# Last-batch scheduling of the gated cross-attention: planned PSUM banks for the score matmuls and a new pacing table for the row-maximum chunks

A Trainium2 kernel in raw Bass, reviewed for correctness before it was run.

## The reference

~~~python
import numpy as np
import jax
import jax.numpy as jnp
def _softmax(x, axis=-1):
    return jax.nn.softmax(x, axis=axis)
def _gelu(x):
    return jax.nn.gelu(x, approximate=True)
def _silu(x):
    return jax.nn.silu(x)
def _sigmoid(x):
    return jax.nn.sigmoid(x)
def _layernorm(x, axis=-1, eps=1e-05):
    m = jnp.mean(x, axis=axis, keepdims=True)
    v = jnp.var(x, axis=axis, keepdims=True)
    return (x - m) / jnp.sqrt(v + eps)
def _scatter_add(tgt, idx, src, axis=0):
    return tgt.at[idx].add(src)
def _segment_sum(src, seg, n):
    return jax.ops.segment_sum(src, seg, n)
kernel_name = 'mk_flamingo_gated_d2_seqx_r4_f535c4'
def setup_inputs(seed: int=0):
    np.random.seed(seed)
    _w = jnp.asarray
    def _rec_inputs():
        import jax
        import jax.numpy as jnp
        _rk = jax.random.key(seed)
        x = -0.0003929 + 0.9999 * jax.random.normal(jax.random.fold_in(_rk, 1), (8, 512, 256), jnp.float32)
        _lenS = 512 - jax.random.randint(jax.random.fold_in(_rk, 7), (8,), 0, max(1, 512 // 4) + 1, jnp.int32)
        _lenS2 = 1601 - jax.random.randint(jax.random.fold_in(_rk, 8), (8,), 0, max(1, 1601 // 4) + 1, jnp.int32)
        _ctx_1024P = jax.random.normal(jax.random.fold_in(_rk, 11), (8, 16, 256), jnp.float32)
        _ctx_1024c = jax.random.dirichlet(jax.random.fold_in(_rk, 511), 0.3 * jnp.ones((16,), jnp.float32), (8, 1601))
        _ctx_1024t = jnp.einsum('bsk,bkd->bsd', _ctx_1024c, _ctx_1024P)
        _ctx_1024t = _ctx_1024t * jax.lax.rsqrt(jnp.mean(jnp.square(_ctx_1024t)) + 1e-12) * 0.953939
        ctx_1024 = 2.81802e-05 + 1.00001 * (_ctx_1024t + 0.3 * jax.random.normal(jax.random.fold_in(_rk, 611), (8, 1601, 256), jnp.float32))
        _validS = jnp.arange(512)[None, :] < _lenS[:, None]
        _validS2 = jnp.arange(1601)[None, :] < _lenS2[:, None]
        _causal = jnp.tril(jnp.ones((512, 512), dtype=bool))
        mask_BxSxS2_ff0 = jnp.where(jnp.ones((8, 512, 1601), dtype=bool), 0.0, -1000000000.0).astype(jnp.float32)
        mask_1x1xSxS2_if1 = jnp.where(jnp.ones((1, 1, 512, 1601), dtype=bool), 1, 0).astype(jnp.int32)
        _g = jax.random.normal(jax.random.fold_in(_rk, 9001), (2, 2), jnp.float32)
        _g = jnp.sign(_g) * jnp.maximum(jnp.abs(_g), 1.0) + (_g == 0) * 1.0
        g_xattn = _g[0]
        g_ffn = _g[1]
        return (x, ctx_1024, mask_BxSxS2_ff0, mask_1x1xSxS2_if1, g_xattn, g_ffn)
    x, ctx_1024, mask_BxSxS2_ff0, mask_1x1xSxS2_if1, g_xattn, g_ffn = _rec_inputs()
    def _L0_xattn_setup():
        import jax, jax.numpy as jnp
        import numpy as np
        B, L, J, D_MODEL, N_HIDDEN = (8, 512, 512, 256, 256)
        key = jax.random.key(seed)
        ks = jax.random.split(key, 6)
        scale = 1.0 / np.sqrt(D_MODEL)
        return {'q': jax.random.normal(ks[0], (B, L, D_MODEL), dtype=jnp.float32), 'k': jax.random.normal(ks[1], (B, J, D_MODEL), dtype=jnp.float32), 'v': jax.random.normal(ks[2], (B, J, D_MODEL), dtype=jnp.float32), 'mask': jnp.zeros((B, L, J), dtype=jnp.float32), 'W_q': jax.random.normal(ks[3], (N_HIDDEN, D_MODEL), dtype=jnp.float32) * scale, 'W_k': jax.random.normal(ks[4], (N_HIDDEN, D_MODEL), dtype=jnp.float32) * scale, 'W_v': jax.random.normal(ks[5], (N_HIDDEN, D_MODEL), dtype=jnp.float32) * scale}
    _L0_xattn_all = _L0_xattn_setup()
    _L0_xattn_in = {k: v for k, v in _L0_xattn_all.items() if k in ('W_q', 'W_k', 'W_v')}
    del _L0_xattn_all
    def _L0_ffn_setup():
        import jax, jax.numpy as jnp
        import numpy as np
        N_HEAD = 16
        N_ACTIVE = 4
        D_MODEL = 256
        D_ATTN = 64
        B = 4
        S = 512
        key = jax.random.key(seed)
        ks = jax.random.split(key, 6)
        sc = 1.0 / np.sqrt(D_MODEL).astype(np.float32)
        return {'x': jax.random.normal(ks[0], (B, S, D_MODEL), jnp.float32), 'Wq': jax.random.normal(ks[1], (D_MODEL, N_HEAD * D_ATTN), jnp.float32) * sc, 'bq': jnp.zeros((N_HEAD * D_ATTN,), jnp.float32), 'Wk': jax.random.normal(ks[2], (D_MODEL, N_HEAD * D_ATTN), jnp.float32) * sc, 'bk': jnp.zeros((N_HEAD * D_ATTN,), jnp.float32), 'Wv': jax.random.normal(ks[3], (D_MODEL, N_HEAD * D_ATTN), jnp.float32) * sc, 'bv': jnp.zeros((N_HEAD * D_ATTN,), jnp.float32), 'Wr': jax.random.normal(ks[4], (D_MODEL, N_HEAD), jnp.float32) * sc, 'br': jnp.zeros((N_HEAD,), jnp.float32), 'Wo': jax.random.normal(ks[5], (N_ACTIVE * D_ATTN, D_MODEL), jnp.float32) * (1.0 / np.sqrt(N_ACTIVE * D_ATTN).astype(np.float32)), 'bo': jnp.zeros((D_MODEL,), jnp.float32)}
    _L0_ffn_all = _L0_ffn_setup()
    _L0_ffn_in = {k: v for k, v in _L0_ffn_all.items() if k in ('Wq', 'bq', 'Wk', 'bk', 'Wv', 'bv', 'Wr', 'br', 'Wo', 'bo')}
    del _L0_ffn_all
    def _L1_xattn_setup():
        import jax, jax.numpy as jnp
        import numpy as np
        D_MODEL = 256
        HEADS = 16
        D_K = D_MODEL // HEADS
        key = jax.random.key(seed)
        ks = jax.random.split(key, 12)
        B, S = (4, 512)
        s = 1.0 / np.sqrt(D_MODEL)
        return {'q': jax.random.normal(ks[0], (B, S, D_MODEL), jnp.float32), 'k': jax.random.normal(ks[1], (B, S, D_MODEL), jnp.float32), 'v': jax.random.normal(ks[2], (B, S, D_MODEL), jnp.float32), 'mask': jnp.ones((1, 1, S, S), jnp.int32), 'w_q': jax.random.normal(ks[3], (D_MODEL, D_MODEL), jnp.float32) * s, 'b_q': jnp.zeros((D_MODEL,), jnp.float32), 'w_k': jax.random.normal(ks[4], (D_MODEL, D_MODEL), jnp.float32) * s, 'b_k': jnp.zeros((D_MODEL,), jnp.float32), 'w_v': jax.random.normal(ks[5], (D_MODEL, D_MODEL), jnp.float32) * s, 'b_v': jnp.zeros((D_MODEL,), jnp.float32), 'w_o': jax.random.normal(ks[6], (D_MODEL, D_MODEL), jnp.float32) * s, 'b_o': jnp.zeros((D_MODEL,), jnp.float32)}
    _L1_xattn_all = _L1_xattn_setup()
    _L1_xattn_in = {k: v for k, v in _L1_xattn_all.items() if k in ('w_q', 'b_q', 'w_k', 'b_k', 'w_v', 'b_v', 'w_o', 'b_o')}
    del _L1_xattn_all
    def _L1_ffn_setup():
        import jax, jax.numpy as jnp
        import numpy as np
        D_MODEL = 256
        MLP_DIM = 1024
        N_EXPERTS = 8
        B, T = (4, 256)
        key = jax.random.key(seed)
        ks = jax.random.split(key, 7)
        scale_in = (1.0 / D_MODEL) ** 0.5
        scale_out = (1.0 / MLP_DIM) ** 0.5
        bound_g = (1.0 / D_MODEL) ** 0.5
        w_gate = jax.random.uniform(ks[0], (D_MODEL, N_EXPERTS), minval=-bound_g, maxval=bound_g, dtype=jnp.float32)
        b_gate = jax.random.uniform(ks[1], (N_EXPERTS,), minval=-bound_g, maxval=bound_g, dtype=jnp.float32)
        W1 = jax.random.uniform(ks[2], (N_EXPERTS, D_MODEL, MLP_DIM), minval=-scale_in, maxval=scale_in, dtype=jnp.float32)
        b1 = jnp.zeros((N_EXPERTS, MLP_DIM), dtype=jnp.float32)
        W2 = jax.random.uniform(ks[3], (N_EXPERTS, MLP_DIM, D_MODEL), minval=-scale_out, maxval=scale_out, dtype=jnp.float32)
        b2 = jnp.zeros((N_EXPERTS, D_MODEL), dtype=jnp.float32)
        x = jax.random.normal(ks[4], (B, T, D_MODEL), dtype=jnp.float32)
        return {'x': x, 'w_gate': w_gate, 'b_gate': b_gate, 'W1': W1, 'b1': b1, 'W2': W2, 'b2': b2}
    _L1_ffn_all = _L1_ffn_setup()
    _L1_ffn_in = {k: v for k, v in _L1_ffn_all.items() if k in ('w_gate', 'b_gate', 'W1', 'b1', 'W2', 'b2')}
    del _L1_ffn_all
    return {'x': x, 'ctx_1024': ctx_1024, 'mask_BxSxS2_ff0': mask_BxSxS2_ff0, 'mask_1x1xSxS2_if1': mask_1x1xSxS2_if1, 'g_xattn': g_xattn, 'g_ffn': g_ffn, 'L0_xattn_W_q': _L0_xattn_in['W_q'], 'L0_xattn_W_k': _L0_xattn_in['W_k'], 'L0_xattn_W_v': _L0_xattn_in['W_v'], 'L0_ffn_Wq': _L0_ffn_in['Wq'], 'L0_ffn_bq': _L0_ffn_in['bq'], 'L0_ffn_Wk': _L0_ffn_in['Wk'], 'L0_ffn_bk': _L0_ffn_in['bk'], 'L0_ffn_Wv': _L0_ffn_in['Wv'], 'L0_ffn_bv': _L0_ffn_in['bv'], 'L0_ffn_Wr': _L0_ffn_in['Wr'], 'L0_ffn_br': _L0_ffn_in['br'], 'L0_ffn_Wo': _L0_ffn_in['Wo'], 'L0_ffn_bo': _L0_ffn_in['bo'], 'L1_xattn_w_q': _L1_xattn_in['w_q'], 'L1_xattn_b_q': _L1_xattn_in['b_q'], 'L1_xattn_w_k': _L1_xattn_in['w_k'], 'L1_xattn_b_k': _L1_xattn_in['b_k'], 'L1_xattn_w_v': _L1_xattn_in['w_v'], 'L1_xattn_b_v': _L1_xattn_in['b_v'], 'L1_xattn_w_o': _L1_xattn_in['w_o'], 'L1_xattn_b_o': _L1_xattn_in['b_o'], 'L1_ffn_w_gate': _L1_ffn_in['w_gate'], 'L1_ffn_b_gate': _L1_ffn_in['b_gate'], 'L1_ffn_W1': _L1_ffn_in['W1'], 'L1_ffn_b1': _L1_ffn_in['b1'], 'L1_ffn_W2': _L1_ffn_in['W2'], 'L1_ffn_b2': _L1_ffn_in['b2']}
def reference(x, ctx_1024, mask_BxSxS2_ff0, mask_1x1xSxS2_if1, g_xattn, g_ffn, L0_xattn_W_q, L0_xattn_W_k, L0_xattn_W_v, L0_ffn_Wq, L0_ffn_bq, L0_ffn_Wk, L0_ffn_bk, L0_ffn_Wv, L0_ffn_bv, L0_ffn_Wr, L0_ffn_br, L0_ffn_Wo, L0_ffn_bo, L1_xattn_w_q, L1_xattn_b_q, L1_xattn_w_k, L1_xattn_b_k, L1_xattn_w_v, L1_xattn_b_v, L1_xattn_w_o, L1_xattn_b_o, L1_ffn_w_gate, L1_ffn_b_gate, L1_ffn_W1, L1_ffn_b1, L1_ffn_W2, L1_ffn_b2):
    import jax
    import jax.numpy as jnp
    def _L0_xattn_ref(q, k, v, mask, W_q, W_k, W_v):
        import jax, jax.numpy as jnp
        import numpy as np
        B, L, J, D_MODEL, N_HIDDEN = (8, 512, 512, 256, 256)
        qp = jnp.einsum('bld,hd->blh', q, W_q)
        kp = jnp.einsum('bjd,hd->bjh', k, W_k)
        vp = jnp.einsum('bjd,hd->bjh', v, W_v)
        scores = jnp.einsum('blh,bjh->blj', qp, kp) / jnp.sqrt(jnp.float32(N_HIDDEN)).astype(qp.dtype)
        scores = scores + mask
        attn = jax.nn.softmax(scores, axis=-1)
        return jnp.einsum('blj,bjh->blh', attn, vp)
    def _L0_ffn_ref(x, Wq, bq, Wk, bk, Wv, bv, Wr, br, Wo, bo):
        import jax, jax.numpy as jnp
        import numpy as np
        N_HEAD = 16
        N_ACTIVE = 4
        D_MODEL = 256
        D_ATTN = 64
        B = 4
        S = 512
        b, s, _ = x.shape
        dist = jax.nn.softmax(jnp.mean(x @ Wr + br, axis=1), axis=-1)
        _, idx = jax.lax.top_k(dist, N_ACTIVE)
        idx = jnp.sort(idx, axis=-1)
        def proj(W, bias):
            return (x @ W + bias).reshape(b, s, N_HEAD, D_ATTN).transpose(0, 2, 1, 3)
        Q = proj(Wq, bq)
        K = proj(Wk, bk)
        V = proj(Wv, bv)
        gather = lambda t: jnp.take_along_axis(t, idx[:, :, None, None], axis=1)
        Qs, Ks, Vs = (gather(Q), gather(K), gather(V))
        scale = 1.0 / jnp.sqrt(jnp.asarray(D_ATTN, x.dtype))
        score = jax.nn.softmax(jnp.einsum('bhqd,bhkd->bhqk', Qs, Ks) * scale, axis=-1)
        O = jnp.einsum('bhqk,bhkd->bhqd', score, Vs)
        O = O.transpose(0, 2, 1, 3).reshape(b, s, N_ACTIVE * D_ATTN)
        return O @ Wo + bo
    def _L1_xattn_ref(q, k, v, mask, w_q, b_q, w_k, b_k, w_v, b_v, w_o, b_o):
        import jax, jax.numpy as jnp
        import numpy as np
        D_MODEL = 256
        HEADS = 16
        D_K = D_MODEL // HEADS
        B, S, _ = q.shape
        def split_heads(x):
            return x.reshape(B, -1, HEADS, D_K).transpose(0, 2, 1, 3)
        query = split_heads(q @ w_q.T + b_q)
        key = split_heads(k @ w_k.T + b_k)
        value = split_heads(v @ w_v.T + b_v)
        scores = jnp.einsum('bhqd,bhkd->bhqk', query, key) / np.sqrt(D_K)
        scores = jnp.where(mask == 0, jnp.float32(-1000000000.0), scores)
        attn = jax.nn.softmax(scores, axis=-1)
        x = jnp.einsum('bhqk,bhkd->bhqd', attn, value)
        x = x.transpose(0, 2, 1, 3).reshape(B, S, D_MODEL)
        return x @ w_o.T + b_o
    def _L1_ffn_ref(x, w_gate, b_gate, W1, b1, W2, b2):
        import jax, jax.numpy as jnp
        import numpy as np
        D_MODEL = 256
        MLP_DIM = 1024
        N_EXPERTS = 8
        B, T = (4, 256)
        b, t, d = x.shape
        x_flat = x.reshape(b * t, d)
        logits = x_flat @ w_gate + b_gate
        probs = jax.nn.softmax(logits, axis=-1)
        route_p = jnp.max(probs, axis=-1)
        route_idx = jnp.argmax(probs, axis=-1)
        h = jnp.einsum('nd,edm->enm', x_flat, W1) + b1[:, None, :]
        h = jax.nn.relu(h)
        y = jnp.einsum('enm,emd->end', h, W2) + b2[:, None, :]
        n = b * t
        out = y[route_idx, jnp.arange(n)] * route_p[:, None]
        return out.reshape(b, t, d)
    x = x + jnp.tanh(g_xattn[0]) * _L0_xattn_ref(_layernorm(x, axis=-1), ctx_1024, ctx_1024, mask_BxSxS2_ff0, L0_xattn_W_q, L0_xattn_W_k, L0_xattn_W_v)
    x = x + jnp.tanh(g_ffn[0]) * _L0_ffn_ref(_layernorm(x, axis=-1), L0_ffn_Wq, L0_ffn_bq, L0_ffn_Wk, L0_ffn_bk, L0_ffn_Wv, L0_ffn_bv, L0_ffn_Wr, L0_ffn_br, L0_ffn_Wo, L0_ffn_bo)
    x = x + jnp.tanh(g_xattn[1]) * _L1_xattn_ref(_layernorm(x, axis=-1), ctx_1024, ctx_1024, mask_1x1xSxS2_if1, L1_xattn_w_q, L1_xattn_b_q, L1_xattn_w_k, L1_xattn_b_k, L1_xattn_w_v, L1_xattn_b_v, L1_xattn_w_o, L1_xattn_b_o)
    x = x + jnp.tanh(g_ffn[1]) * _L1_ffn_ref(_layernorm(x, axis=-1), L1_ffn_w_gate, L1_ffn_b_gate, L1_ffn_W1, L1_ffn_b1, L1_ffn_W2, L1_ffn_b2)
    return x
_drawn_inputs = setup_inputs
def setup_inputs(seed=0):
    import zlib
    import numpy as np
    out = dict(_drawn_inputs(seed))
    spreads = {'g_ffn': (-1.0, 0.6),
     'L0_ffn_bq': (0.0, 0.8),
     'L0_ffn_bk': (0.0, 0.8),
     'L0_ffn_bv': (0.0, 0.1),
     'L0_ffn_br': (0.0, 0.1),
     'L0_ffn_bo': (0.0, 0.1),
     'L1_xattn_b_q': (0.0, 0.449),
     'L1_xattn_b_k': (0.0, 0.8),
     'L1_xattn_b_v': (0.0, 0.1),
     'L1_xattn_b_o': (0.0, 0.1),
     'L1_ffn_b1': (0.0, 0.8),
     'L1_ffn_b2': (0.0, 0.454)}
    factors = {'L1_ffn_b_gate': 6.312}
    for name, (base, spread) in spreads.items():
        noise = np.random.default_rng([zlib.crc32(name.encode()), seed]).standard_normal(out[name].shape)
        drawn = base * np.exp(spread * noise) if base else spread * noise
        out[name] = jnp.asarray(drawn.astype(out[name].dtype))
    for name, factor in factors.items():
        out[name] = (out[name] * factor).astype(out[name].dtype)
    return out
~~~

## The kernel before

This version passed the check below.

Parts that the change does not touch are left out, as marked.

~~~python
from collections import namedtuple
from contextlib import ExitStack
import numpy as np
import concourse.bass as bass
from concourse import mybir
from concourse.bass import IndirectOffsetOnAxis
F32 = mybir.dt.float32
BF16 = mybir.dt.bfloat16
I32 = mybir.dt.int32
U32 = mybir.dt.uint32
ALU = mybir.AluOpType
ACT = mybir.ActivationFunctionType
AX = mybir.AxisListType
B, S, C, D = 8, 512, 1601, 256
P = 128
QT = S // P
KD = D // P
CT = -(-C // P)
CL = C - (CT - 1) * P
EPS = 1e-5
A_CH = [(0, 512), (512, 512), (1024, 512), (1536, C - 1536)]
M_N = C // 4
M_CH = [(0, M_N), (M_N, M_N), (2 * M_N, M_N), (3 * M_N, C - 3 * M_N)]
NCH = 4
HALF = 2 * M_N
HB, DB, ACTIVE = 16, 64, 4
HC, DC = 16, 16
GH = 4
NG = HC // GH
KPART = ((0, 3), (3, 2), (5, 1))
QPART = (0, 0, 0, 1, 1, 2)
NR = len(QPART)
ROWS = NR * DC
STK = ROWS + 3
NSC = GH * QT * NCH
VP = -(-CT // 2)
UN = CT * GH
NU = NG * UN
RING = 8
NE, FF = 8, 1024
FM = FF // P
TOK = B * S
NT = TOK // P
TS = 128
ET = TOK // TS + NE - 1
NH = TS // P
NJ = ET * NH
TE = NT - QT
RW = 2 * D + 16
XB = 4
WB = 6
MASKED = -float(2.0 ** 100)
MB, F0, F1, F2, SB, VB = (0, 1), 2, 3, 4, (5, 6), 7
MB_END = MB + (F0, F1)
MT = (47, 46, 47, 47)
PIECES = ("0001212322232223211111210112221321001111113300000000",
          "0002203232320132102231233322111111031002110100000000",
          "0001001211031002110222133323330021330113312300000000",
          "0000000000032223311121332223311121221122211320000000")
U_O1, U_O2, U_LD, U_XD, U_GATE = (8, 10), (13, 16), 18, (28, 30), 33
U_OA, U_LB, U_XB, U_RL = (29, 32), 34, (41, 44), 50
U_K, U_V = [34 + 4 * i for i in range(8)], [36 + 4 * i for i in range(7)]
U_QB, U_KB, U_VB = (66, 68), (70, 72), (74, 76)
U_LA, U_XA = 68, (77, 80)
U_SB = [79 + 5 * k + 3 * (k >= 4) for k in range(8)]
U_TB = [U_SB[i // 2] + 6 + 2 * (i % 2) for i in range(16)]
U_PVB, U_OB, U_LC = (U_SB[3] + 11, U_SB[7] + 11), (132, 133), 135
U_QG, U_XC, U_QC = (136, 138), (143, 146), (150, 152)
U_S = [141, 144, 147, 149] + [154 + 12 * t + d for t in range(3) for d in (0, 3, 6, 8)]
U_T = [U_S[4 * t + 3] + 4 + 2 * j for t in range(QT) for j in range(4)]
U_PV = [199 + 13 * c // 10 for c in range(2 * CT)]
N_LO = 6
Plan = namedtuple("Plan", "SC OA LB XB RL K V QB KB VB LA XA SB TB PVB OB LC QG XC QC S T PV wrap ctx")
LOOP = Plan(SC=12, OA=U_OA, LB=U_LB, XB=U_XB, RL=U_RL, K=U_K, V=U_V, QB=U_QB, KB=U_KB, VB=U_VB, LA=U_LA, XA=U_XA,
            SB=U_SB, TB=U_TB, PVB=U_PVB, OB=U_OB, LC=U_LC, QG=U_QG, XC=U_XC, QC=U_QC, S=U_S, T=U_T, PV=U_PV,
            wrap=NU, ctx=170)
O_SB = [111 + 3 * k + 3 * (k >= 4) for k in range(8)]
FIRST = Plan(SC=49, OA=(75, 77), LB=79, XB=(86, 88), RL=92, K=[78, 80, 94, 96, 98, 99, 100, 101],
             V=[79, 81, 82, 90, 93, 95, 97], QB=(104, 105), KB=(106, 107), VB=(108, 109), LA=0, XA=(7, 9),
             SB=O_SB, TB=[O_SB[i // 2] + 6 + 2 * (i % 2) for i in range(16)], PVB=(O_SB[3] + 11, O_SB[7] + 11),
             OB=(150, 151), LC=153, QG=(10, 12), XC=(161, 163), QC=(165, 167),
             S=[14, 15, 16, 17, 18, 19, 20, 21, 26, 27, 28, 29, 34, 35, 36, 37],
             T=[22, 23, 24, 25, 30, 31, 32, 33, 38, 39, 40, 41, 43, 44, 45, 46],
             PV=[48 + c for c in range(2 * CT)], wrap=0, ctx=0)
SECOND = FIRST._replace(LA=100, XA=(112, 115), QG=(153, 155),
                        S=[168, 170, 172, 174] + [178 + 10 * t + d for t in range(3) for d in (0, 2, 4, 6)],
                        T=[178 + 10 * t + 2 * j for t in range(QT) for j in range(4)],
                        PV=[216 + c for c in range(sum(u < NU for u in U_PV))], ctx=180)
W_PIECE, W_ROWS = (186, 218), 222
W_END = 226
class Ticks:
    def __init__(self, sem):
        self.sem, self.base, self.n = sem, 0, 0
    def tick(self):
        self.n += 1
        return self.sem, 1
    def now(self):
        return self.base + self.n
HBK = FM * TS // 512
def h_place(j, m):
    return 2 + (HBK * j + m // (FM // HBK)) % 4, m % (FM // HBK) * TS
def rows(c):
    return P if c < CT - 1 else CL
def chunks(g, v):
    upto = [sum(int(d) for d in PIECES[g][:w]) for w in (v, v + 1)]
    return range(*upto)
def chunk(i):
    half, r = i // (NSC // 2), i % (NSC // 2)
    return r // (QT * 2), r // 2 % QT, 2 * half + r % 2
def m_ring(bb, g):
    if bb == 0 and g == 0:
        return MB + SB
    return MB_END if bb == B - 1 and g else MB
def s_bank(v):
    return SB[v % 2]
def ring_a(n, i):
    return (MB + (F0, F1))[i % 4] if n == 0 else (F0, F1)[i % 2]
def turn_a_bank(n, i):
    return (F2, SB[0])[i % 2] if n == 0 else F2
def k_bank(n, u):
    return MB[u % 2] if n == 0 else F0
def v_bank(n, i):
    return SB[i % 2] if n == 0 else F1
def kb_bank(n, m):
    return (MB if n == 0 else (F0, F1))[m]
def vb_bank(n, m):
    return (SB if n == 0 else (F0, F1))[m]
def ring_b(n, i):
    return ((F0, F1), MB)[i // 2 % 2][i % 2] if n == 0 else (F0, F1)[i % 2]
def turn_b_bank(n, i):
    return (F2, SB[0])[i % 2] if n == 0 else F2
def weigh_b_bank(n, p):
    return SB[1] if n == 0 and p == 0 else F2
def norm_a(n):
    return (0, 2)[n] if n < 2 else 4 * n - 3
# ... lines 136 to 139 left out
def norm_d(n):
    return 4 * n + 7 if n < B - 2 else 3 * B + n
def past(engine, signal, n):
    if not isinstance(n, int) or n > 0:
        engine.wait_ge(signal, n)
def flamingo(nc, a):
    ctx_stack = ExitStack()
    with ctx_stack:
        def sem(name):
            return ctx_stack.enter_context(nc.semaphore(name))
        def sb(name, shape, dt):
            return ctx_stack.enter_context(nc.sbuf_tensor(name, shape, dt))
        PS = ctx_stack.enter_context(nc.psum_tensor("PS", [P, 8, 512], F32))
# ... lines 153 to 187 left out
        rsB = sb("rsB", [P, ACTIVE * QT], F32)
        mxC = sb("mxC", [P, GH, QT, NCH], F32)
        nmC = sb("nmC", [P, QT, GH], F32)
        nmr = sb("nmr", [P, QT, GH], F32)
# ... lines 192 to 201 left out
        def carve(region, size):
            at = [0]
            def take(dims, dt, parts=P):
                n = int(np.prod(dims)) * (4 if dt in (F32, I32, U32) else 2)
                words = -(-n // 4)
                ap = region[0:parts, at[0]:at[0] + words]
                at[0] += words
                assert at[0] <= size, (at[0], size)
                if dt is not F32:
                    ap = ap.bitcast(dt)
                if dt in (BF16,) and words * 2 != int(np.prod(dims)):
                    ap = ap[:, 0:int(np.prod(dims))]
                names = "abcd"[:len(dims)]
                if len(dims) > 1:
                    ap = ap.rearrange(f"p ({' '.join(names)}) -> p {' '.join(names)}",
                                      **{k: v for k, v in zip(names, dims)})
                return ap
            return take
        R_AB = 10882
        R = 47536 - 1024 + 1088
# ... lines 222 to 305 left out
        dramK = nc.dram_tensor("dramK", (B, HC, 3 * DC, C), BF16, kind="Internal").ap()
        dramQ = nc.dram_tensor("dramQ", (B, HC, ROWS, S), BF16, kind="Internal").ap()
        dramV = nc.dram_tensor("dramV", (B, P, CT, HC * (DC + 1)), F32, kind="Internal").ap()
        dramR = nc.dram_tensor("dramR", (TOK, RW), F32, kind="Internal").ap()
# ... lines 310 to 347 left out
        NK, NW = 3, 14
        block = ctx_stack.enter_context(nc.Block())
        @block.sync
        def _(sp):
# ... lines 352 to 417 left out
            def attend(b, u):
# ... lines 419 to 433 left out
                if v == 30:
                    if g < NG - 2 and b >= 0:
                        sp.wait_ge(pe_st, NU * b + u - 2)
                        load_k(b, g + 2, 0)
                    elif g >= NG - 2 and n < B:
# ... lines 439 to 679 left out
        def _(act):
# ... lines 681 to 683 left out
            def evac_xT(L, k):
                act.wait_ge(pe_xT, 2 * L + k + 1)
                act.activation(xT[:, k, :], PS[:, F2, :], ACT.Copy).then_inc(a_xT, 1)
            def exp_a(n, t):
                act.wait_ge(v_nmA, QT * n + t + 1)
                act.activation(wA(n, t), wA(n, t), ACT.Exp, bias=nmA[:, t:t + 1],
                               accum_out=rsA[:, t:t + 1]).then_inc(a_expA, 1)
            def evac_pa(n, i):
# ... lines 692 to 694 left out
                if j < 3:
                    act.activation(ptA[:, 4 * j:4 * j + 4, t * P:(t + 1) * P],
                                   PS[:, bank, :].rearrange("p (c q) -> p c q", c=4), ACT.Copy).then_inc(a_ptA, 1)
                else:
                    act.activation(ptA[0:CL, CT - 1, t * P:(t + 1) * P], PS[0:CL, bank, 0:P],
# ... lines 700 to 706 left out
            def exp_b(n, i):
                act.wait_ge(v_nmB, 16 * n + i + 1)
                past(act, pe_tB, 16 * n + i - 3)
                act.activation(pB[i % 4], PS[:, ring_b(n, i), :], ACT.Exp, bias=nmB[:, i:i + 1],
                               accum_out=rsB[:, i:i + 1]).then_inc(a_expB, 1)
            def evac_pb(n, i):
# ... lines 713 to 719 left out
            def evac_qg(n, k):
                act.wait_ge(pe_qg, 2 * n + k + 1)
                act.activation(qgA[:, k, :], PS[:, (F0, F1)[k], :], ACT.Copy).then_inc(a_qg, 1)
            def evac_v(n, i):
                act.wait_ge(pe_vp, VP * n + i + 1)
                past(act, v_stored[i % 2], 16 * ((4, 3)[i % 2] * n + i // 2))
                bank = v_bank(n, i)
                if 2 * i + 1 < CT:
                    out = vs[:, i % 2, :, :, 0:DC]
                    src = PS[:, bank, :].rearrange("p (c h d) -> p c h d", c=2, h=HC)
                else:
                    out = vs[0:CL, i % 2, 0, :, 0:DC]
                    src = PS[0:CL, bank, 0:D].rearrange("p (h d) -> p h d", h=HC)
                act.activation(out, src, ACT.Copy).then_inc(a_vp, 1)
            def give_out(b, u):
                e = b - 1
                for k in range(KD):
                    if u == U_O1[k] + 1:
                        act.wait_ge(pe_aT, 2 * e + k + 1)
                        act.activation(aoT[:, k, :], PS[:, F2, :], ACT.Copy).then_inc(a_aT, 1)
                    if u == U_XD[k] + 1:
                        evac_xT(norm_d(e), k)
                if u == U_GATE + 4:
                    act.wait_ge(v_gd, e + 1)
                    act.activation(lgd[:], lgd[:], ACT.Exp).then_inc(a_ge, 1)
            def prepare(n, u, p):
                for k in range(KD):
                    if u + p.wrap == p.PV[CT * (k + 1) - 1] + 1:
                        act.wait_ge(pe_otA, 2 * n + k + 1)
                        act.activation(otA[:, k, :], PS[:, (F0, F1)[k], :], ACT.Copy).then_inc(a_otA, 1)
                    if u == p.XB[k] + 1:
                        evac_xT(norm_b(n), k)
# ... lines 752 to 764 left out
                if u == p.RL + 2:
                    act.wait_ge(v_rm, n + 1)
                    act.activation(rt[0:1, 2, :], rt[0:1, 1, :], ACT.Exp,
                                   accum_out=rt[0:1, 3, 0:1]).then_inc(a_re, 1)
                for i in range(VP):
# ... lines 770 to 777 left out
                for i in range(16):
                    if u == p.SB[i // 2] + 2 + i % 2:
                        exp_b(n, i)
            def start_next(m, u, p):
# ... lines 782 to 791 left out
                        exp_a(m, t)
            def copy_rows(bb, g):
                act.wait_ge(pe_mT, NG * bb + g + 1)
                act.activation(mrow[:], PS[0:3 * GH, MB[0], 0:S // 2].bitcast(BF16), ACT.Copy).then_inc(a_mrow, 1)
            def evac_o(bb, g):
                act.wait_ge(pe_pv, UN * bb + CT * (g + 1))
                act.activation(oc, PS[:, VB, :], ACT.Copy).then_inc(a_oc, 1)
            def attend(b, u):
                n = b + 1
                g, v = u // UN, u % UN
                if v == MT[g]:
                    if g < NG - 1:
                        copy_rows(b, g + 1)
                    elif n < B:
                        copy_rows(n, 0)
                r = rows(v // GH)
                act.wait_ge(pe_st, NU * b + u + 1)
                past(act, pe_pv, UN * b + (u - RING) // GH + 1)
                act.activation(pr[u % RING][0:r, :], PS[0:r, s_bank(v), :], ACT.Exp).then_inc(a_expC, 1)
                if v == 2 and g:
                    evac_o(b, g - 1)
            for w in range(W_END):
                prepare(0, w, FIRST)
                start_next(0, w, FIRST)
                start_next(1, w, SECOND)
                if w == 41:
                    act.wait_ge(pe_bv, 1)
                    act.activation(ao[:, 0, :], PS[:, VB, 0:D], ACT.Copy).then_inc(a_bv, 1)
                if w == 42:
                    set_gains()
                if w == W_ROWS + 2:
                    copy_rows(0, 0)
            for b in range(B):
                for u in range(NU):
                    attend(b, u)
                    if b >= 1 and u == 2:
                        evac_o(b - 1, NG - 1)
# ... lines 829 to 836 left out
            for j in range(2):
                act.wait_ge(pe_aT, 2 * e + j + 1)
                act.activation(aoT[:, :, 2 * j * P:2 * (j + 1) * P],
                               PS[:, (F2, F0)[j], :].rearrange("p (k q) -> p k q", k=KD), ACT.Copy).then_inc(a_aT, 1)
            for j in range(2):
                act.wait_ge(pe_xT, 2 * LD + j + 1)
                act.activation(xT[:, :, 2 * j * P:2 * (j + 1) * P],
                               PS[:, (F2, F0)[j], :].rearrange("p (k q) -> p k q", k=KD), ACT.Copy).then_inc(a_xT, 1)
            act.wait_ge(v_gd, B)
            act.activation(lgd[:], lgd[:], ACT.Exp).then_inc(a_ge, 1)
            def hidden(j):
                par = j % WB
                act.wait_ge(w1_loaded[par], 32 * (j // WB + 1))
                for m in range(FM):
                    bank, at = h_place(j, m)
                    act.wait_ge(pe_h, HBK * j + m // (FM // HBK) + 1)
                    act.activation(hT[:, m, :], PS[:, bank, at:at + TS], ACT.Relu,
                                   bias=b1[par][:, m:m + 1]).then_inc(a_h, 1)
            for j in range(ET):
                hidden(j)
        @block.tensor
        def _(pe):
            mm, tr = nc.tensor.matmul, nc.tensor.transpose
            FB = (F0, F1)
# ... lines 861 to 870 left out
            def warm(n):
                for _ in range(n):
                    mm(PS[:, SB[0], :].rearrange("p (t q) -> p t q", t=QT), identb[:],
                       identb[:].unsqueeze(1).broadcast_to([P, QT, P]), start=True, stop=True)
            def turn_x(L, k):
                pe.wait_ge(v_xn, 4 * L + 4)
                past(pe, a_xT, 2 * L + k)
                for t in range(QT):
                    last = tr(PS[:, F2, t * P:(t + 1) * P], xn[:, t, k * P:(k + 1) * P], ident[:])
                last.then_inc(pe_xT, 1)
            def project_qg(n, LA, m, piece):
                pe.wait_ge(a_xT, 2 * LA + 2)
                past(pe, v_oB, QT * (n - 1) + 2 * m + 2 if n else 0)
                for k in range(KD):
                    last = mm(PS[:, FB[m], :], gA[:, k, m * P:(m + 1) * P], xT[:, k, :],
# ... lines 886 to 889 left out
            def score_a(n, i, piece):
# ... lines 891 to 896 left out
                else:
                    past(pe, v_ttr, i - 3)
                if n == 1 and i < 2:
                    pe.wait_ge(v_tq, i + 1)
# ... lines 901 to 1062 left out
            def turn_o(e, k):
                if k == 0:
# ... lines 1065 to 1069 left out
                    else:
                        pe.wait_ge(v_lg, B - 1)
                else:
                    pe.wait_ge(a_aT, 2 * e + 1)
# ... lines 1074 to 1097 left out
            def project_v(n, i, piece):
# ... lines 1099 to 1104 left out
                else:
                    pe.wait_ge(a_vp, VP * n + i)
                for c in range(2 * i, min(2 * i + 2, CT)):
                    for k in range(KD):
                        last = mm(PS[0:rows(c), v_bank(n, i), c % 2 * D:(c % 2 + 1) * D],
# ... lines 1110 to 1129 left out
            def prepare(n, u, p, piece=nothing):
# ... lines 1131 to 1139 left out
                for k in range(KD):
# ... lines 1141 to 1143 left out
                    if u == p.XB[k]:
                        if k == 0 and n >= 2:
                            pe.wait_ge(v_lg, n - 1)
                        turn_x(norm_b(n), k)
                        piece()
# ... lines 1149 to 1173 left out
                for k in range(8):
                    if u == p.SB[k]:
                        score_b(n, k)
                        piece()
# ... lines 1178 to 1190 left out
                    if u == p.S[i]:
                        score_a(m, i, piece)
                        piece()
                for i in range(16):
                    if u == p.T[i]:
                        turn_a(m, i)
                        piece()
                if u in p.PV:
                    weigh_a(m, p.PV.index(u))
                    piece()
            def scores_c(bb, g, i, with_mask):
                h, t, j = chunk(i)
                if i == 0:
                    past(pe, a_mrow, NG * bb + g)
                    pe.wait_ge(qs_loaded[(NG * bb + g) % 3], 16 * ((NG * bb + g) // 3 + 1))
                    pe.wait_ge(ks_lo[g % 2], 16 * len(KPART) * (2 * bb + g // 2 + 1))
                if i == NSC // 2:
                    pe.wait_ge(ks_hi[g % 2], 16 * len(KPART) * (2 * bb + g // 2 + 1))
                ring = m_ring(bb, g)
                past(pe, v_mx, NG * NSC * bb + NSC * g + i - len(ring) + 1)
                c0, w = M_CH[j]
                bank = ring[i % len(ring)]
                last = mm(PS[:, bank, 0:w], qs[(NG * bb + g) % 3][0:ROWS, h, t * P:(t + 1) * P],
                          ks[g % 2][0:ROWS, h, c0:c0 + w], start=True, stop=True)
                if with_mask:
                    for c in range(c0 // P, -(-(c0 + w) // P)):
                        lo, hi = max(c0 - c * P, 0), min(c0 + w - c * P, rows(c))
                        last = mm(PS[:, bank, c * P + lo - c0:c * P + hi - c0],
                                  maskT[0:rows(c), c, t * P:(t + 1) * P], identb[0:rows(c), lo:hi],
                                  start=False, stop=True, skip_group_check=True)
                last.then_inc(pe_sC, 1)
            def transpose_m(bb, g):
                pe.wait_ge(v_np, NG * bb + g + 1)
                for t in range(QT):
                    last = tr(PS[0:3 * GH, MB[0], t * P // 2:(t + 1) * P // 2].bitcast(BF16),
                              npt[:, t, :, :].rearrange("p r h -> p (r h)"), identb[:])
                last.then_inc(pe_mT, 1)
            def scores_t(b, g, v, with_mask):
                c, h = v // GH, v % GH
                r, U = rows(c), NU * b + UN * g + v
                if v == 0:
                    pe.wait_ge(m_loaded, 16 * (NG * b + g + 1))
                    pe.wait_ge(ks_hi[g % 2], 16 * len(KPART) * (2 * b + g // 2 + 1))
                past(pe, a_expC, U - 1)
                bank = s_bank(v)
                last = mm(PS[0:r, bank, :], ks[g % 2][0:STK, h, c * P:c * P + r], qs[(NG * b + g) % 3][0:STK, h, :],
                          start=True, stop=not with_mask)
                if with_mask:
                    last = mm(PS[0:r, bank, :], identb[0:r, 0:r], maskT[0:r, c, :], start=False, stop=True)
                last.then_inc(pe_st, 1)
            def values_c(bb, g, c):
                if c == 0:
                    past(pe, v_ao, NG * bb + g)
                if g == 0 and c == 0:
                    pe.wait_ge(vc_lo, 16 * (bb + 1))
                if g == 0 and c == N_LO:
                    pe.wait_ge(vc_hi, 16 * (bb + 1))
                pe.wait_ge(a_expC, NU * bb + UN * g + GH * (c + 1))
                r = rows(c)
                for h in range(GH):
                    last = mm(PS[32 * h:32 * h + DC + 1, VB, :], vc[0:r, c, g * GH + h, :],
                              pr[(UN * g + GH * c + h) % RING][0:r, :], start=c == 0, stop=c == CT - 1)
                last.then_inc(pe_pv, 1)
            def transpose_o(bb, g):
                pe.wait_ge(a_oc, NG * bb + g + 1)
                for t in range(QT):
                    last = tr(PS[:, VB, t * P:(t + 1) * P], oc[:, t * P:(t + 1) * P], ident[:])
                last.then_inc(pe_oT, 1)
            def ahead_of(b, u):
                g, v = u // UN, u % UN
                if g < NG - 1:
                    return (b, g + 1, chunks(g, v)) if 0 <= b < B else (b, g + 1, ())
                return (b + 1, 0, chunks(g, v)) if 0 <= b + 1 < B else (b + 1, 0, ())
            def step(b, u, with_mask):
                g, v = u // UN, u % UN
                nb, ng, ahead = ahead_of(b, u)
                if v == MT[g] and 0 <= nb < B:
                    transpose_m(nb, ng)
                if 0 <= b < B:
                    scores_t(b, g, v, with_mask)
                todo = iter(ahead)
                def piece():
                    for i in todo:
                        scores_c(nb, ng, i, with_mask)
                        break
                piece()
                if 0 <= b < B:
                    if v == 2 and g:
                        values_c(b, g - 1, CT - 1)
                    if v == 4 and g:
                        transpose_o(b, g - 1)
# ... lines 1282 to 1294 left out
                if b == B - 1 and u == 163:
                    pe.wait_ge(v_oh, 1)
                    ohf = oh[:, 0:TE, :].rearrange("p t e -> p (t e)")
                    mm(PS[:, F2, 0:TE * NE], lt, ohf, start=True, stop=True).then_inc(pe_rank, 1)
                    mm(PS[:, F2, TE * NE:2 * TE * NE], onesD, ohf, start=True, stop=True).then_inc(pe_rank, 1)
                for i in todo:
                    scores_c(nb, ng, i, with_mask)
# ... lines 1302 to 1326 left out
            def attend(with_mask):
                for w in range(W_PIECE[0], W_END):
                    open_step(w, with_mask)
                for b in range(B):
                    for u in range(NU):
                        step(b, u, with_mask)
            for w in range(W_PIECE[0]):
# ... lines 1334 to 1344 left out
            for j in range(2):
                if j == 0:
                    pe.wait_ge(v_half, 1)
                    pe.wait_ge(v_lg, B - 1)
                else:
                    pe.wait_ge(v_ao, NG * B)
                for k in range(KD):
                    for i in range(2):
                        last = tr(PS[:, (F2, F0)[j], (2 * k + i) * P:(2 * k + i + 1) * P],
                                  ao[:, 2 * j + i, k * P:(k + 1) * P], ident[:])
                last.then_inc(pe_aT, 1)
            for j in range(2):
                pe.wait_ge(a_aT, 2 * e + j + 1)
                for i in range(2):
                    for k in range(KD):
                        last = mm(PS[:, (F1, MB[0])[j], i * D:(i + 1) * D], aoT[:, k, (2 * j + i) * P:(2 * j + i + 1) * P],
                                  woC[:, k, :], start=k == 0, stop=k == KD - 1)
                last.then_inc(pe_oC, 1)
# ... lines 1363 to 1437 left out
        def _(dve):
# ... lines 1439 to 1480 left out
            def add_mask(n, i):
# ... lines 1482 to 1494 left out
                if i % 4 == 3:
                    dve.wait_ge(v_ttr, 16 * n + i + 1)
                    v.tensor_reduce(nmA[:, t:t + 1], mxA, AX.X, ALU.max, negate=True).then_inc(v_nmA, 1)
            def scale_a(n):
                dve.wait_ge(a_expA, QT * n + QT)
# ... lines 1500 to 1511 left out
            def route_1(n):
# ... lines 1513 to 1515 left out
                dve.wait_ge(v_self, own.now())
                v.tensor_reduce(rt[0:1, 3, 1:2], lrow, AX.X, ALU.max).then_inc(*own.tick())
                dve.wait_ge(v_self, own.now())
                v.tensor_scalar(drow, lrow, rt[0:1, 3, 1:2], None, ALU.subtract).then_inc(v_rm, 1)
# ... lines 1520 to 1573 left out
            def gate_1(e):
                bank = F1 if e == B - 1 else F2
                dve.wait_ge(pe_gate, e + 1)
                v.tensor_tensor(lg[:], PS[:, bank, 0:QT * NE].rearrange("p (t e) -> p t e", t=QT),
                                bgD[:].unsqueeze(1).broadcast_to([P, QT, NE]), ALU.add).then_inc(v_lg, 1)
                dve.wait_ge(v_lg, e + 1)
                dve.nop(nofuse=True)
                for t in range(QT):
# ... lines 1582 to 1589 left out
            def gate_2(e):
                dve.wait_ge(a_ge, e + 1)
                v.tensor_reduce(ssum[:], lgd[:], AX.X, ALU.add).then_inc(*own.tick())
                dve.wait_ge(v_self, own.now())
                v.reciprocal(rw[:], ssum[:]).then_inc(*own.tick())
# ... lines 1595 to 1624 left out
            def prepare(n, u, p, piece):
# ... lines 1626 to 1646 left out
                if u == p.XB[1] + 2:
                    dve.wait_ge(a_xT, 2 * norm_b(n) + 2)
                    v.tensor_reduce(msum, xT, AX.X, ALU.add).then_inc(v_ms, 1)
                if u == p.RL + 1:
                    route_1(n)
# ... lines 1652 to 1659 left out
                for m in range(2):
                    if u == p.QB[m] + 1:
                        dve.wait_ge(pe_qB, 2 * n + m + 1)
                        v.tensor_scalar(qB[:, m, :], PS[:, (F0, F1)[m], :], bs[:, m, 0:1], 1.0 / 8.0,
                                        ALU.add, ALU.mult).then_inc(v_qB, 1)
                    if u == p.PVB[m] + 2:
# ... lines 1666 to 1670 left out
                    if u == p.QC[m] + 1:
                        dve.wait_ge(pe_qC, 2 * n + m + 1)
                        v.tensor_scalar(tq[:, m, :], PS[:, (F0, F1)[m], :], bqC[:, m:m + 1], 0.25,
                                        ALU.add, ALU.mult).then_inc(v_tq, 1)
                    if u == p.QC[m] + 3:
# ... lines 1676 to 1683 left out
                for i in range(16):
                    if u == p.SB[i // 2] + 1 + i % 2:
                        max_b(n, i)
                        piece()
                    if u == p.SB[i // 2] + 4 + i % 2:
                        normalise(n, i)
                        piece()
# ... lines 1691 to 1704 left out
                if w == 0:
                    dve.wait_ge(ld["x"], 16 * (m + 1))
                if w in (0, 1):
                    ln_stats(xin, (2 * w, 2 * w + 1))
                    piece()
                if w == 2:
                    ln_aggr()
                    piece()
                if w in (5, 6):
                    ln_norm(norm_a(m), xin, (2 * w - 10, 2 * w - 9))
                    piece()
                for i in range(16):
                    if u == p.S[i] + 1:
                        add_mask(m, i)
                        piece()
            def maxima(bb, g, i):
                h, t, j = chunk(i)
                dve.wait_ge(pe_sC, NG * NSC * bb + NSC * g + i + 1)
                v.tensor_reduce(mxC[:, h, t, j:j + 1], PS[:, m_ring(bb, g)[i % len(m_ring(bb, g))], 0:M_CH[j][1]], AX.X,
                                ALU.max).then_inc(v_mx, 1)
            def split_m(bb, g):
                dve.wait_ge(v_mx, NG * NSC * bb + NSC * (g + 1))
                v.tensor_reduce(nmC[:].rearrange("p t h -> p h t"), mxC[:], AX.X, ALU.max,
                                negate=True).then_inc(*own.tick())
                dve.wait_ge(v_self, own.now())
                past(dve, pe_mT, NG * bb + g)
                v.tensor_copy(npt[:, :, 0, :], nmC[:]).then_inc(*own.tick())
                dve.wait_ge(v_self, own.now())
                v.tensor_tensor(nmr[:], nmC[:], npt[:, :, 0, :], ALU.subtract).then_inc(*own.tick())
                dve.wait_ge(v_self, own.now())
                v.tensor_copy(npt[:, :, 1, :], nmr[:]).then_inc(*own.tick())
                dve.wait_ge(v_self, own.now())
                v.tensor_tensor(npt[:, :, 2, :], nmr[:], npt[:, :, 1, :], ALU.subtract).then_inc(v_np, 1)
            def heads_out(bb, g):
                dve.wait_ge(pe_oT, NG * bb + g + 1)
                src = PS[:, VB, :].rearrange("p (t h d) -> p t h d", t=QT, h=GH)
                v.reciprocal(rcC[:], src[:, :, :, DC]).then_inc(*own.tick())
                dve.wait_ge(v_self, own.now())
                for t in range(QT):
                    ins = v.tensor_tensor(
                        ao[:, t, g * GH * DC:(g + 1) * GH * DC].rearrange("p (h d) -> p h d", h=GH),
                        src[:, t, :, 0:DC], rcC[:, t, :].unsqueeze(2).broadcast_to([P, GH, DC]), ALU.mult)
                    if t == QT - 1:
                        ins.then_inc(v_ao, 1)
                    elif t == 1 and bb == B - 1 and g == NG - 1:
                        ins.then_inc(v_half, 1)
                    else:
                        ins.then_inc(*own.tick())
            def ahead_of(b, u):
                g, v = u // UN, u % UN
                if g < NG - 1:
                    return (b, g + 1, chunks(g, v)) if 0 <= b < B else (b, g + 1, ())
                return (b + 1, 0, chunks(g, v)) if 0 <= b + 1 < B else (b + 1, 0, ())
            def alone(ins):
                ins.then_inc(*own.tick())
                dve.wait_ge(v_self, own.now())
            def mark(t0, t1):
                n = t1 - t0
                v.tensor_tensor(oh[:, t0:t1, :], expert[:, t0:t1].unsqueeze(2).broadcast_to([P, n, NE]),
                                iota_e.unsqueeze(1).broadcast_to([P, n, NE]), ALU.is_equal).then_inc(v_oh, 1)
            def split_rank(t0, t1, rank):
                n = t1 - t0
                alone(v.tensor_tensor(pick[:, t0:t1, :], rank, oh[:, t0:t1, :], ALU.mult))
                alone(v.tensor_reduce(rk[:, t0:t1], pick[:, t0:t1, :], AX.X, ALU.add))
                alone(v.tensor_tensor(over[:, 0:n, :], rk[:, t0:t1].unsqueeze(2).broadcast_to([P, n, NT - 1]),
                                      iota_q.unsqueeze(1).broadcast_to([P, n, NT - 1]), ALU.is_ge))
                alone(v.tensor_reduce(rq[:, t0:t1], over[:, 0:n, :], AX.X, ALU.add))
                alone(v.scalar_tensor_tensor(out=rr[:, t0:t1], in0=rq[:, t0:t1], scalar=-float(P), in1=rk[:, t0:t1],
                                             op0=ALU.mult, op1=ALU.add))
                alone(v.tensor_scalar(pmr[:, t0:t1], rr[:, t0:t1], -1.0, lane, ALU.mult, ALU.add))
                for i in range(t0, t1):
# ... lines 1776 to 1783 left out
            def rank_early():
                dve.wait_ge(pe_rank, 2)
                alone(v.tensor_copy(tot, PS[:, F2, TE * NE:2 * TE * NE].rearrange("p (t e) -> p t e", t=TE)))
                src, step_, n_pass = tot, 1, 0
                while step_ < TE:
# ... lines 1789 to 1793 left out
                alone(v.tensor_tensor(tot, src, tot, ALU.subtract))
                alone(v.tensor_tensor(tot, tot, PS[:, F2, 0:TE * NE].rearrange("p (t e) -> p t e", t=TE), ALU.add))
                split_rank(0, TE, tot)
            dve.wait_ge(pe_set, KD)
# ... lines 1798 to 1815 left out
            for b in range(B):
                for u in range(NU):
                    g, w = u // UN, u % UN
                    nb, ng, ahead = ahead_of(b, u)
                    if w == 5 and g:
# ... lines 1821 to 1845 left out
            for j in range(2):
# ... lines 1847 to 1849 left out
                for t in (2 * j, 2 * j + 1):
                    v.scalar_tensor_tensor(out=xc[:, t, :], in0=PS[:, (F1, MB[0])[j], t % 2 * D:(t % 2 + 1) * D],
                                           scalar=tg[:, 1:2], in1=xc[:, t, :], op0=ALU.mult,
                                           op1=ALU.add).then_inc(v_oC, 1)
# ... lines 1854 to 1875 left out
            alone(v.tensor_reduce(top, used, AX.X, ALU.max))
            v.tensor_scalar(tex, texf, top, None, ALU.min).then_inc(v_tex, 1)
            v.tensor_scalar(tbase, tbase, float(NH), None, ALU.mult).then_inc(*own.tick())
            def columns(t0, t1, pieces):
# ... lines 1880 to 1926 left out
def kernel(**inputs):
# ... lines 1928 to 1968 left out
    for name, x in arrays.items():
        x = np.ascontiguousarray(x)
        feeds[f"in_{name}"] = x
        aps[name] = nc.dram_tensor(f"in_{name}", x.shape, mybir.dt.from_np(x.dtype), kind="ExternalInput").ap()
    aps["out"] = nc.dram_tensor("out", (B, S, D), F32, kind="ExternalOutput").ap()
# ... lines 1974 to 1977 left out
~~~

## The change

In the last batch no further projections compete for PSUM, so the change gives the freed banks to the layer-1 cross-attention. `maxima_plan` and `score_plan` simulate the order of use, choose the least recently used bank for each matmul, and record how many earlier reads must be finished before that bank is overwritten. `PIECES_END` spreads the 64 row-maximum chunks of each remaining head group evenly over the 52 steps of the previous group, and the transposed scores get a third bank, then six in the final group.

~~~diff
--- before.py
+++ after.py
@@ -50,14 +50,15 @@
 XB = 4
 WB = 6
 MASKED = -float(2.0 ** 100)
 MB, F0, F1, F2, SB, VB = (0, 1), 2, 3, 4, (5, 6), 7
-MB_END = MB + (F0, F1)
+MB_END = MB + (F0, F2)
 MT = (47, 46, 47, 47)
 PIECES = ("0001212322232223211111210112221321001111113300000000",
           "0002203232320132102231233322111111031002110100000000",
           "0001001211031002110222133323330021330113312300000000",
           "0000000000032223311121332223311121221122211320000000")
+PIECES_END = "0001" + "1122" * 10 + "11100000"
 U_O1, U_O2, U_LD, U_XD, U_GATE = (8, 10), (13, 16), 18, (28, 30), 33
 U_OA, U_LB, U_XB, U_RL = (29, 32), 34, (41, 44), 50
 U_K, U_V = [34 + 4 * i for i in range(8)], [36 + 4 * i for i in range(7)]
 U_QB, U_KB, U_VB = (66, 68), (70, 72), (74, 76)
@@ -100,20 +101,43 @@
 def h_place(j, m):
     return 2 + (HBK * j + m // (FM // HBK)) % 4, m % (FM // HBK) * TS
 def rows(c):
     return P if c < CT - 1 else CL
-def chunks(g, v):
-    upto = [sum(int(d) for d in PIECES[g][:w]) for w in (v, v + 1)]
+def chunks(b, g, v):
+    table = PIECES[g] if b < B - 1 else PIECES_END
+    upto = [sum(int(d) for d in table[:w]) for w in (v, v + 1)]
     return range(*upto)
 def chunk(i):
     half, r = i // (NSC // 2), i % (NSC // 2)
     return r // (QT * 2), r // 2 % QT, 2 * half + r % 2
 def m_ring(bb, g):
     if bb == 0 and g == 0:
         return MB + SB
-    return MB_END if bb == B - 1 and g else MB
-def s_bank(v):
-    return SB[v % 2]
+    if bb < B - 1 or g == 0:
+        return MB
+    return MB_END[:3] if g == 1 else MB_END
+def maxima_plan():
+    plan, last, count = {}, {}, 0
+    for bb in range(B):
+        for g in range(NG):
+            for i in range(NSC):
+                bank = min(m_ring(bb, g), key=lambda k: last.get(k, -1))
+                plan[bb, g, i] = bank, last.get(bank, -1) + 1
+                last[bank] = count
+                count += 1
+    return plan
+def score_plan():
+    plan, last = [], {}
+    for U in range(NU * B):
+        b, u = divmod(U, NU)
+        ring = SB
+        if b == B - 1:
+            ring = SB + (F1,) if u < (NG - 1) * UN else SB + (F1,) + MB + (F0,)
+        bank = min(ring, key=lambda k: last.get(k, -1))
+        plan.append((bank, last.get(bank, -1) + 1))
+        last[bank] = U
+    return plan
+M_PLAN, S_PLAN = maxima_plan(), score_plan()
 def ring_a(n, i):
     return (MB + (F0, F1))[i % 4] if n == 0 else (F0, F1)[i % 2]
 def turn_a_bank(n, i):
     return (F2, SB[0])[i % 2] if n == 0 else F2
@@ -806,9 +830,9 @@
                         copy_rows(n, 0)
                 r = rows(v // GH)
                 act.wait_ge(pe_st, NU * b + u + 1)
                 past(act, pe_pv, UN * b + (u - RING) // GH + 1)
-                act.activation(pr[u % RING][0:r, :], PS[0:r, s_bank(v), :], ACT.Exp).then_inc(a_expC, 1)
+                act.activation(pr[u % RING][0:r, :], PS[0:r, S_PLAN[NU * b + u][0], :], ACT.Exp).then_inc(a_expC, 1)
                 if v == 2 and g:
                     evac_o(b, g - 1)
             for w in range(W_END):
                 prepare(0, w, FIRST)
@@ -1205,12 +1229,13 @@
                     pe.wait_ge(qs_loaded[(NG * bb + g) % 3], 16 * ((NG * bb + g) // 3 + 1))
                     pe.wait_ge(ks_lo[g % 2], 16 * len(KPART) * (2 * bb + g // 2 + 1))
                 if i == NSC // 2:
                     pe.wait_ge(ks_hi[g % 2], 16 * len(KPART) * (2 * bb + g // 2 + 1))
-                ring = m_ring(bb, g)
-                past(pe, v_mx, NG * NSC * bb + NSC * g + i - len(ring) + 1)
+                if bb == B - 1 and g == 2 and i == 0:
+                    pe.wait_ge(v_lg, B - 1)
+                bank, before = M_PLAN[bb, g, i]
+                past(pe, v_mx, before)
                 c0, w = M_CH[j]
-                bank = ring[i % len(ring)]
                 last = mm(PS[:, bank, 0:w], qs[(NG * bb + g) % 3][0:ROWS, h, t * P:(t + 1) * P],
                           ks[g % 2][0:ROWS, h, c0:c0 + w], start=True, stop=True)
                 if with_mask:
                     for c in range(c0 // P, -(-(c0 + w) // P)):
@@ -1230,10 +1255,12 @@
                 r, U = rows(c), NU * b + UN * g + v
                 if v == 0:
                     pe.wait_ge(m_loaded, 16 * (NG * b + g + 1))
                     pe.wait_ge(ks_hi[g % 2], 16 * len(KPART) * (2 * b + g // 2 + 1))
-                past(pe, a_expC, U - 1)
-                bank = s_bank(v)
+                bank, before = S_PLAN[U]
+                past(pe, a_expC, before)
+                if U == NU * B - UN:
+                    pe.wait_ge(v_mx, NG * NSC * B)
                 last = mm(PS[0:r, bank, :], ks[g % 2][0:STK, h, c * P:c * P + r], qs[(NG * b + g) % 3][0:STK, h, :],
                           start=True, stop=not with_mask)
                 if with_mask:
                     last = mm(PS[0:r, bank, :], identb[0:r, 0:r], maskT[0:r, c, :], start=False, stop=True)
@@ -1258,10 +1285,10 @@
                 last.then_inc(pe_oT, 1)
             def ahead_of(b, u):
                 g, v = u // UN, u % UN
                 if g < NG - 1:
-                    return (b, g + 1, chunks(g, v)) if 0 <= b < B else (b, g + 1, ())
-                return (b + 1, 0, chunks(g, v)) if 0 <= b + 1 < B else (b + 1, 0, ())
+                    return (b, g + 1, chunks(b, g, v)) if 0 <= b < B else (b, g + 1, ())
+                return (b + 1, 0, chunks(b, g, v)) if 0 <= b + 1 < B else (b + 1, 0, ())
             def step(b, u, with_mask):
                 g, v = u // UN, u % UN
                 nb, ng, ahead = ahead_of(b, u)
                 if v == MT[g] and 0 <= nb < B:
@@ -1719,9 +1746,9 @@
                         piece()
             def maxima(bb, g, i):
                 h, t, j = chunk(i)
                 dve.wait_ge(pe_sC, NG * NSC * bb + NSC * g + i + 1)
-                v.tensor_reduce(mxC[:, h, t, j:j + 1], PS[:, m_ring(bb, g)[i % len(m_ring(bb, g))], 0:M_CH[j][1]], AX.X,
+                v.tensor_reduce(mxC[:, h, t, j:j + 1], PS[:, M_PLAN[bb, g, i][0], 0:M_CH[j][1]], AX.X,
                                 ALU.max).then_inc(v_mx, 1)
             def split_m(bb, g):
                 dve.wait_ge(v_mx, NG * NSC * bb + NSC * (g + 1))
                 v.tensor_reduce(nmC[:].rearrange("p t h -> p h t"), mxC[:], AX.X, ALU.max,
@@ -1752,10 +1779,10 @@
                         ins.then_inc(*own.tick())
             def ahead_of(b, u):
                 g, v = u // UN, u % UN
                 if g < NG - 1:
-                    return (b, g + 1, chunks(g, v)) if 0 <= b < B else (b, g + 1, ())
-                return (b + 1, 0, chunks(g, v)) if 0 <= b + 1 < B else (b + 1, 0, ())
+                    return (b, g + 1, chunks(b, g, v)) if 0 <= b < B else (b, g + 1, ())
+                return (b + 1, 0, chunks(b, g, v)) if 0 <= b + 1 < B else (b + 1, 0, ())
             def alone(ins):
                 ins.then_inc(*own.tick())
                 dve.wait_ge(v_self, own.now())
             def mark(t0, t1):
~~~

## The check

The check is the build for the chip, then a run in the instruction-level simulator with its race detector on. The run must end, and the outputs must be finite and agree with the reference within bounds. The ways it can end:

A. it passes
B. a data race: two accesses to the same memory (SBUF, PSUM or DRAM) that nothing orders, a PSUM bank conflict among them
C. a semaphore race: a wait that different increments can meet, or an increment or clear that is not ordered with a wait and can change what the wait sees
D. deadlock or hang: instructions wait on each other for ever, whether the build finds the cycle, the simulator stops, or the run times out
E. NaN or inf turns up in an output or on the way
F. wrong values: finite, but they differ from the reference by more than the check allows
G. a read of memory that was never written or still holds another tile's data, or an access out of bounds
H. the build refuses the kernel: no space, an operand or instruction that the hardware rules do not allow, or a check of the builder such as low-precision accumulation
I. the chip stops the program with an error

## The review, before the run

Constants: UN = 52, NU = 208, NSC = 64, B = 8. TensorE's program order within `step` decides most of what follows.

**Pacing table against the transpose step (least trusted).** `PIECES_END = "0001" + "1122" * 10 + "11100000"` has 52 digits summing to 1 + 60 + 3 = 64, so the count is right. Its last nonzero digits are at v = 44, 45 and 46. The visible ends of the old tables are eight zeros, so their last chunk is at v = 43.

`MT = (47, 46, 47, 47)` is unchanged. `step` begins with `if v == MT[g] and 0 <= nb < B: transpose_m(nb, ng)`. Only later does it issue `scores_c` through `piece()` and `for i in todo`.

Take b = 7, g = 1, v = 46, so the group ahead is (7, 2):
- The sum of the first 46 digits is 63, so `chunks(7, 1, 46)` is `range(63, 64)`. Chunk 63 belongs to this same step, behind the transpose.
- `transpose_m(7, 2)` does `pe.wait_ge(v_np, NG * bb + g + 1)`, which is v_np ≥ 31.
- The 31st increment of v_np is at the end of `split_m(7, 2)`. That first does `dve.wait_ge(v_mx, NG * NSC * bb + NSC * (g + 1))`, which is v_mx ≥ 1984.
- The 1984th v_mx comes from `maxima(7, 2, 63)`, which waits for pe_sC ≥ 1792 + 128 + 64 = 1984.
- TensorE has issued 1983 chunks. The 1984th stands behind its own wait for v_np.

This is a cycle: TensorE waits for VectorE, and VectorE waits for a matmul that TensorE has not reached. The hidden DVE lines that call `split_m` cannot break it, because the v_mx wait holds wherever the call stands. If `split_m` were placed too early for the new table, VectorE would stop even sooner. For g = 0 and g = 2 the transpose is at 47, one step after the last chunk, so TensorE's order is sound there.

**Maxima banks.** For (0, 0) the least-recently-used choice gives 0, 1, 5, 6 in turn, with threshold i − 3 as before. Later groups, up to (7, 0), alternate banks 0 and 1. When the ring changes, the threshold counts the bank's last actual reader. `transpose_m` also writes MB[0], but chunk 0 of the next group waits for `a_mrow`. Safe.

**F0 in (7, 1).** Its first use carries threshold 0. Earlier users are the preparation of batch 7. The `a_mrow` wait follows `split_m(7, 0)`, which is after VectorE consumed `tq`. Safe.

**F2 in groups 2 and 3.** `pe.wait_ge(v_lg, B - 1)` puts the first use after `gate_1(6)` read F2. The rank matmuls at u = 163 come after the v_mx ≥ 2048 wait at u = 156. Safe.

**Score banks.** For b < 7, `S_PLAN` gives bank v % 2 and threshold U − 1, as before. F1 first appears at U = 1456 with threshold 0. The `m_loaded` wait at v = 0 runs back through `copy_rows`, `transpose_m` and `split_m`, after F1's preparation readers. MB and F0 join at U = 1612, where `pe.wait_ge(v_mx, NG * NSC * B)` stands before the matmul. The MB[0] row copy is covered by `m_loaded`. ScalarE reads the same `S_PLAN` entry. Safe.

**Tail.** F0 is rewritten after `v_ao >= NG * B`. F1 and MB[0] are rewritten after `a_aT`, behind all exponentials in ScalarE's order. Safe.

**Other points.** `pr` still has eight slots guarded by `pe_pv`. Shapes, dtypes and arithmetic do not change. Both visible callers of `chunks` pass b. The semaphore increments are unchanged.

Chances: A 4%, B 3%, C 1%, D 89%, E 0.5%, F 1%, G 0.5%, H 0.5%, I 0.5%.

Forecast: D

## The result

The version deadlocked.

~~~text
DeadlockException: Deadlock detected!
simulate(): machine quiescent with 45 timeline(s) still parked — deadlock:
  core 0 I-1552: parked on SemWait { wait: SyncWait { sync_type: semaphore, id: 186, ant_name: Some("a_mrow"), wait_mode: sem_ge_imm, wait_value: Some(30), wait_reg: None }, receive_overhead_ns: 0 }
  core 0 I-3181: parked on SemWait { wait: SyncWait { sync_type: semaphore, id: 132, ant_name: Some("v_var"), wait_mode: sem_ge_imm, wait_value: Some(32), wait_reg: None }, receive_overhead_ns: 35 }
  core 0 I-3184: parked on DeviceAcquire { device: Engine { engine: Pool, component: WAIT_STAGE }, role: OTHER, parts: DeviceParts { mask: 65535, mode: 0 } }
  core 0 I-47436: parked on DeviceAcquire { device: Engine { engine: PE, component: WAIT_STAGE }, role: OTHER, parts: DeviceParts { mask: 65535, mode: 0 } }
  core 0 I-47436: parked on SemWait { wait: SyncWait { sync_type: semaphore, id: 184, ant_name: Some("v_np"), wait_mode: sem_ge_imm, wait_value: Some(30), wait_reg: None }, receive_overhead_ns: 29 }
  core 0 I-47437: parked on DeviceAcquire { device: Engine { engine: PE, component: WAIT_STAGE }, role: OTHER, parts: DeviceParts { mask: 65535, mode: 0 } }
  core 0 I-47438: parked on DeviceAcquire { device: Engine { engine: PE, component: WAIT_STAGE }, role: OTHER, parts: DeviceParts { mask: 65535, mode: 0 } }
  core 0 I-47439: parked on DeviceAcquire { device: Engine { engine: PE, component: WAIT_STAGE }, role: OTHER, parts: DeviceParts { mask: 65535, mode: 0 } }
  core 0 I-47441: parked on DeviceAcquire { device: Engine { engine: PE, component: WAIT_STAGE }, role: OTHER, parts: DeviceParts { mask: 65535, mode: 0 } }
  core 0 I-47443: parked on DeviceAcquire { device: Engine { engine: PE, component: WAIT_STAGE }, role: OTHER, parts: DeviceParts { mask: 65535, mode: 0 } }
  core 0 I-47444: parked on DeviceAcquire { device: Engine { engine: PE, component: WAIT_STAGE }, role: OTHER, parts: DeviceParts { mask: 65535, mode: 0 } }
  core 0 I-47445: parked on DeviceAcquire { device: Engine { engine: PE, component: WAIT_STAGE }, role: OTHER, parts: DeviceParts { mask: 65535, mode: 0 } }
  core 0 I-47456: parked on DeviceAcquire { device: Engine { engine: PE, component: ISSUE_Q
~~~

## The repair

A later version passed the same check. Against the failing version:

~~~diff
--- before.py
+++ after.py
@@ -51,19 +51,19 @@
 WB = 6
 MASKED = -float(2.0 ** 100)
 MB, F0, F1, F2, SB, VB = (0, 1), 2, 3, 4, (5, 6), 7
 MB_END = MB + (F0, F2)
 MT = (47, 46, 47, 47)
 PIECES = ("0001212322232223211111210112221321001111113300000000",
           "0002203232320132102231233322111111031002110100000000",
           "0001001211031002110222133323330021330113312300000000",
           "0000000000032223311121332223311121221122211320000000")
-PIECES_END = "0001" + "1122" * 10 + "11100000"
+PIECES_END = "0012" + "1122" * 10 + "10000000"
 U_O1, U_O2, U_LD, U_XD, U_GATE = (8, 10), (13, 16), 18, (28, 30), 33
 U_OA, U_LB, U_XB, U_RL = (29, 32), 34, (41, 44), 50
 U_K, U_V = [34 + 4 * i for i in range(8)], [36 + 4 * i for i in range(7)]
 U_QB, U_KB, U_VB = (66, 68), (70, 72), (74, 76)
 U_LA, U_XA = 68, (77, 80)
 U_SB = [79 + 5 * k + 3 * (k >= 4) for k in range(8)]
 U_TB = [U_SB[i // 2] + 6 + 2 * (i % 2) for i in range(16)]
 U_PVB, U_OB, U_LC = (U_SB[3] + 11, U_SB[7] + 11), (132, 133), 135
 U_QG, U_XC, U_QC = (136, 138), (143, 146), (150, 152)
~~~

## Why

The fault is the end of `PIECES_END = "0001" + "1122" * 10 + "11100000"` against the fixed steps in `MT = (47, 46, 47, 47)`. The first four digits issue 1 chunk and the ten repeats 60, so chunks 0 to 60 are out after v = 43. Chunk 61 follows at v = 44, chunk 62 at 45 and chunk 63 at 46.

**Where TensorE stands.** The PE wait is for `v_np` at 30. The printed wait on that semaphore is in `transpose_m`, with value `NG * bb + g + 1`, so bb = 7 and g = 1. In TensorE's order this stands at the head of step v = 47 of group 0 in batch 7. All 64 chunks of (7, 1) stand before it, up to chunk 63 in step 46. TensorE has therefore issued everything that VectorE needs for this group.

Chunk 63 itself first waited on `v_mx`. In (7, 1) the three-bank plan goes 2, 0, 1 and round again, so chunk 63 reuses chunk 60's bank with threshold 1792 + 64 + 60 + 1 = 1917. TensorE passed that wait, so VectorE had finished the maxima of chunks 0 to 60.

**Where VectorE must stand.** The 30th `v_np` ends `split_m(7, 1)`. That function first waits for `v_mx` at 1792 + 128 = 1920, and in the printed code only VectorE's own `maxima` raises `v_mx`. The `pe_sC` values that the last three maxima need are already supplied. The later `pe_mT` wait in `split_m` was met by the transpose of (7, 0). The reading that fits is that `split_m(7, 1)` stands in VectorE's order ahead of at least one of the maxima for chunks 61 to 63. VectorE then waits for an increment that stands behind its own wait, and TensorE waits for VectorE.

The parked wait on `a_mrow` at 30 is downstream: `copy_rows(7, 1)` follows this transpose.

**A second cycle.** The next group shows another in printed lines. At g = 1 the transpose for (7, 2) is at v = 46, ahead of chunk 63 in the same step. The run never reached it.

**The repair.** One line changes. `"0012" + "1122" * 10 + "10000000"` is still 52 digits summing to 64, but chunk 63 now comes at v = 44. The distance from last chunk to transpose becomes 3, 2 and 3 steps for g = 0, 1 and 2, where the failing table had 1, 0 and 1. The tables that passed had 4, 3, 4 and 3. Every chunk now precedes its transpose in printed lines, and the passing run shows that every maximum precedes its split, so both cycles are removed, not silenced. The bank plans, the extra `v_lg` and `v_mx` waits and the six-bank score ring are untouched by the repair, so they are not the cause.

**Not settled.** The call of `split_m` is in lines left out, and the printed part of the message shows no recognisable VectorE wait. The exact step of the call is therefore inferred. Moving the transposes and splits later, with the failing table kept, is another possible repair; it was not run.

## On a chip

It would hang a chip as well, because the waits are real semaphore instructions, TensorE's matmuls and VectorE's instructions keep program order, and no increment could ever satisfy them. This rests on the code and on the Trainium skill's "Debugging Trainium Hangs", which names an unsatisfiable set of semaphore waits as a cause of kernel-level hangs.

## The review in hindsight

The letter and the line were right: comparing the end of `PIECES_END` with the unchanged `MT` decided it. The predicted place was not where the run stopped. The review put the cycle at `transpose_m(7, 2)` with v_np at 31; the run stopped one group earlier, at v_np 30.

For group 0 the review said "so TensorE's order is sound there". That is true of TensorE, but it left VectorE's order to one conditional sentence: "If `split_m` were placed too early for the new table, VectorE would stop even sooner." That sentence describes the likely first stop.

"The visible ends of the old tables are eight zeros" is also wrong for the fourth table, which ends in seven; its last chunk is at v = 44. Measuring each passing table against its `MT` entry gives gaps of 4, 3, 4 and 3 steps. The new gaps of 1, 0 and 1 would have marked groups 0 and 2 as doubtful too, although the call of `split_m` is not printed.

## What to carry to other kernels

When a table that paces producer work is replaced, check its last entry against every fixed step that consumes the total, on each engine that walks the same table. A correct sum and length do not show that the work ends in time. An engine that waits on a semaphore only it raises needs every increment that the wait counts earlier in its own program order. Measure the slack of the old, passing tables and treat any smaller slack as unproven.
